# A change to a kernel

A Trainium2 kernel in raw Bass. Each change is traced through the code before it is run; then its result is given, and at the end why.

## The inputs

The reference program's inputs, by name, type and shape:

~~~text
x: float32 [128, 64, 128]
adj: int32 [128, 64, 64]
L0_gnn_W: float32 [128, 128]
L0_gnn_a: float32 [256, 1]
L0_ffn_Wg: float32 [8, 128]
L0_ffn_bg: float32 [8]
L0_ffn_W1: float32 [8, 512, 128]
L0_ffn_b1: float32 [8, 512]
L0_ffn_W2: float32 [8, 128, 512]
L0_ffn_b2: float32 [8, 128]
L1_gnn_weight: float32 [3, 128, 128]
L1_gnn_w_ih: float32 [384, 128]
L1_gnn_w_hh: float32 [384, 128]
L1_gnn_b_ih: float32 [384]
L1_gnn_b_hh: float32 [384]
L1_ffn_gate_w: float32 [128, 16]
L1_ffn_gate_b: float32 [16]
L1_ffn_w1: float32 [16, 128, 256]
L1_ffn_w2: float32 [16, 128, 256]
L1_ffn_w3: float32 [16, 256, 128]
~~~

## The kernel

This version passes the check below. Parts that the changes do not touch are left out, as marked.

~~~python
import concourse.bass as bass
from concourse import mybir
from contextlib import ExitStack
F32 = mybir.dt.float32
BF16 = mybir.dt.bfloat16
I32 = mybir.dt.int32
U32 = mybir.dt.uint32
ALU = mybir.AluOpType
ACT = mybir.ActivationFunctionType
AX = mybir.AxisListType
P = 128
GRAPHS, N, D = 128, 64, 128
TOKENS = GRAPHS * N
NT = TOKENS // P
G = 4
NG = NT // G
GN = G * P
PAIR = 2
UNROLL = 8
TURN = 4
# ... lines 21 to 24 left out
HELD = 4
FLIGHTS = 2 * UNROLL
DOUBLE = 2 * P
# ... lines 28 to 34 stand in the diff
E0, H0 = 8, 512
E1, H1 = 16, 256
TOPK = 2
LAYERS = 3
REGION = TOKENS + P
ROW = D + 1
class Steps:
    def __init__(self, sem, names):
        self.sem, self.names = sem, names.split()
    def upto(self, name, s):
        return s * len(self.names) + (self.names.index(name) + 1)
def wait(eng, steps, name, s):
    if type(s) is int and s < 0:
        return
    eng.wait_ge(steps.sem, steps.upto(name, s))
def alone(eng, c):
    eng.nop(nofuse=True)
# ... lines 52 to 69 left out
def program(nc, x, adj, gat_w, gat_wT, gat_a2, gate0_w, gate0_b, w1, b1, w2, b2,
            gnn_wT, w_ihT, w_hhT, b_ih, b_hh, gate1_w, gate1_b, w12, w3, out):
    with ExitStack() as ctx:
# ... lines 73 to 76 left out
        c.queue0 = nc.dram_tensor("queue0", (E0 * (REGION + P), ROW), F32, kind="Internal").ap()
# ... lines 78 to 80 left out
        c.x = sb("x_res", [P, NT, D])
        c.ident = sb("ident", [P, P])
        c.before = sb("before", [P, P], BF16)
# ... lines 84 to 86 left out
        c.carry = sb("carry", [P, E1])
# ... lines 88 to 108 left out
        c.landed = [[ctx.enter_context(nc.semaphore(f"landed{b}_{q}")) for q in range(SPREAD)] for b in range(TURN)]
# ... lines 110 to 116 left out
        c.rows = [sb(f"rows{q}", [P, TOPK, G, ROW]) for q in range(TURN)]
        c.slots = [sb(f"slots{q}", [P, TOPK, G], U32) for q in range(TURN)]
# ... lines 119 to 190 left out
    m.stats = sb(name + "_stats", [P, G, 6])
# ... lines 192 to 195 left out
    m.shift = sb(name + "_shift", [P, G])
# ... lines 197 to 204 left out
        last = v.bn_stats(m.stats[:, t, :], c.x[:, at.s * G + t, :])
    last.then_inc(V.sem, 1)
def statistics_2(v, c, m, V, at):
    wait(v, V, "stats", at.s)
    alone(v, c)
    for t in range(G):
        last = v.bn_aggr(m.mv[:, t, :], m.stats[:, t, :])
    last.then_inc(V.sem, 1)
def statistics_3(v, c, m, V, Gs, at):
    wait(v, V, "agg", at.s)
    wait(v, Gs, "shift", at.back(1))
    v.tensor_scalar(m.minus_mean[:], m.mv[:, :, 0], -1.0, None, ALU.mult)
    v.tensor_scalar(m.vare[:], m.mv[:, :, 1], EPS, None, ALU.add).then_inc(V.sem, 1)
def rstd_and_shift(pool, c, m, V, Gs, A, at):
    wait(pool, V, "vare", at.s)
    wait(pool, A, "normed", at.back(1))
    pool.tensor_tensor(m.rstd[:], m.vare[:], c.half_neg[:], ALU.pow).then_inc(Gs.sem, 1)
    wait(pool, Gs, "rstd", at.s)
    pool.tensor_tensor(m.shift[:], m.minus_mean[:], m.rstd[:], ALU.mult).then_inc(Gs.sem, 1)
def normalise(act, c, m, Gs, A, dst, at):
    wait(act, Gs, "shift", at.s)
    for t in range(G):
        last = act.activation(dst[:, t, 0:D], c.x[:, at.s * G + t, :], ACT.Identity,
                              bias=m.shift[:, t:t + 1], scale=m.rstd[:, t:t + 1])
# ... lines 229 to 238 left out
def route_best(v, c, r, V, at, experts_n):
    s, b = at.s, at.b
    wait(v, V, "scores", s)
    alone(v, c)
    for t in range(G):
        last = v.max(r.top[b][:, t, :], r.score[:, t, 0:experts_n])
# ... lines 245 to 248 left out
        last = v.max_index(r.where[:, t, :], r.top[b][:, t, :], r.score[:, t, 0:experts_n])
# ... lines 250 to 264 left out
def route_ranks(v, c, r, V, Q, at, experts_n):
    s, b = at.s, at.b
    carry = c.carry[:, 0:experts_n]
    wait(v, Q, "ranked", s)
    wait(v, V, "carried", at.back(1))
    v.tensor_tensor(r.rank[:], r.ps_rank[:, 0:G * experts_n].rearrange("p (t e) -> p t e", t=G),
                    carry[:, None, :].to_broadcast([P, G, experts_n]), ALU.add).then_inc(V.sem, 1)
    wait(v, V, "ranked", s)
    v.tensor_tensor(carry, r.ps_rank[:, G * experts_n:(G + 1) * experts_n], carry, ALU.add).then_inc(V.sem, 1)
    for k in range(TOPK):
        v.tensor_tensor(r.pick[k][:], r.hot[k][b][:], r.rank[:], ALU.mult).then_inc(r.picked, 1)
def route_slots(v, c, r, V, A, at):
# ... lines 277 to 281 left out
    v.tensor_copy(c.slots[s % TURN][:], r.slotf[:]).then_inc(V.sem, 1)
# ... lines 283 to 294 left out
def route_tensor(pe, c, r, V, VR, Q, at, experts_n):
    wait(pe, V, "both", at.s)
    wait(pe, VR, "carried", at.back(1))
# ... lines 298 to 305 left out
    r.score = sb(prefix + "score", [P, G, experts_n])
# ... lines 307 to 320 left out
    for one, before in zip(c.landed[q], c.landed_before[q]):
# ... lines 322 to 325 left out
def queue_rows(pool, c, queue, q, first=0, last=TOPK * G):
    for m in range(first, last):
        k, t = divmod(m, G)
        pool.indirect_dma_start(
            out=queue, out_offset=bass.IndirectOffsetOnAxis(ap=c.slots[q][:, k, t:t + 1], axis=0),
            in_=c.rows[q][:, k, t, :], in_offset=None).then_inc(c.landed[q][m % SPREAD], 16)
# ... lines 332 to 334 left out
    def sem(name):
        return ctx.enter_context(nc.semaphore(prefix + name))
# ... lines 337 to 407 left out
def table_of_rest_1(v, c, b, experts_n):
    v.tensor_copy(c.carry_i[0:1, 0:experts_n], c.carry[0:1, 0:experts_n]).then_inc(b.carry_made, 1)
# ... lines 410 to 444 left out
def load_pairs(nc, sp, c, queue, layer, experts_n, s):
    rows = nc.values_load_multi_w_load_instructions(
# ... lines 447 to 450 left out
def load_pair(sp, c, queue, layer, s, rows):
    for t in range(PAIR):
        sp.dma_start(c.xq[s % HELD][:, t, :], queue[bass.ds(rows[t], P), :]).then_inc(c.arrived[s % HELD], 16)
def begin_experts(nc, sp, c, b, queue, layer, experts_n, last):
    write_table(sp, c, b, 0, KNOWN // PACK)
    sp.wait_ge(b.written, 16 * 2)
    for q in range(TURN):
        wait_landed(sp, c, q, (last - q) // TURN + 1)
    for s in range(0, HELD, 2):
        first, second = load_pairs(nc, sp, c, queue, layer, experts_n, s)
# ... lines 461 to 472 left out
class TokenTables:
# ... lines 474 to 476 left out
        def sem(name):
            return c.semaphore("tt_" + name)
        n = self.n = experts_n
        self.batches = DOUBLES // FOUR
# ... lines 481 to 494 left out
        self.rows = sb("rows", [1, DOUBLES], I32)
# ... lines 496 to 517 left out
    def doubles_1(self, v, c):
        self.sum_counts(v, c, 0, DOUBLE.bit_length() - 1)
        v.tensor_tensor_scan(self.upto[:, 1:], self.unit[:], self.count[:], 0.0, ALU.mult, ALU.add)
        v.drain()
    def doubles_2(self, v, c):
        n = self.n
        v.tensor_tensor(self.open[:], self.upto[:], self.taken[:], ALU.subtract)
        v.tensor_tensor(self.base[:, 0:n], self.taken[:, 1:], self.upto[:, 0:n], ALU.subtract)
        v.drain()
        v.scalar_tensor_tensor(out=self.base[:, 0:n], in0=self.base[:, 0:n], scalar=float(DOUBLE),
                               in1=c.region[0:1, 0:n], op0=ALU.mult, op1=ALU.add)
        passed = self.passed[:, 0:FOUR, :]
        v.tensor_tensor(passed, self.open[:, None, 1:].to_broadcast([1, FOUR, n]),
                        bc(c.iota_single[0:1, 0:FOUR], n), ALU.is_le)
        v.scalar_tensor_tensor(out=self.taken[:], in0=self.taken[:], scalar=float(FOUR), in1=self.upto[:],
                               op0=ALU.add, op1=ALU.min)
        v.drain()
    def doubles_3(self, v, c, batch):
        n = self.n
        passed, weighed, row = self.passed[:, 0:FOUR, :], self.weighed[:, 0:FOUR, 0:n - 1], self.row[:, 0:FOUR]
        at = slice(batch * FOUR, (batch + 1) * FOUR)
        v.tensor_tensor(self.delta[:, 0:n - 1], self.base[:, 1:n], self.base[:, 0:n - 1], ALU.subtract)
        v.tensor_reduce(self.expert[:, 0:FOUR], passed, AX.X, ALU.add)
        v.drain()
        v.tensor_tensor(weighed, passed[:, :, 0:n - 1], self.delta[:, None, 0:n - 1].to_broadcast([1, FOUR, n - 1]),
                        ALU.mult)
        v.tensor_tensor(self.expert[:, 0:FOUR], self.expert[:, 0:FOUR], c.digit[0:1, :], ALU.mult)
        v.drain()
        v.tensor_reduce(row, weighed, AX.X, ALU.add)
        with self.exact():
            v.tensor_reduce(self.words[:, batch:batch + 1], self.expert[:, 0:FOUR], AX.X, ALU.add)
        v.drain()
        v.scalar_tensor_tensor(out=self.rows[:, at], in0=row, scalar=self.base[:, 0:1], in1=c.step_double[0:1, :],
                               op0=ALU.add, op1=ALU.add).then_inc(self.made, 1)
    def singles_1(self, v, c):
        n = self.n
        v.tensor_copy(c.carry_i[0:1, 0:n], c.carry[0:1, 0:n]).then_inc(self.carry_made, 1)
# ... lines 555 to 597 left out
class TileExperts:
    def __init__(self, nc, eng, tables):
        self.nc, self.eng, self.tables, self.words = nc, eng, tables, {}
    def __call__(self, slot, t):
        tables, tile = self.tables, slot.p if slot.double else (slot.p - DOUBLES) * PAIR + t
        key = (slot.double, tile // FOUR)
        if key not in self.words:
            if slot.double:
                self.eng.wait_ge(tables.made, tile // FOUR + 1)
            else:
                self.eng.wait_ge(tables.singles_made, 1)
# ... lines 609 to 613 left out
def gat_and_experts(nc, c, x, adj, gat_w, gat_wT, gat_a2, gate_w, gate_b, weights, small_weights, up_b, down_b):
    with ExitStack() as ctx:
# ... lines 616 to 619 left out
        def sem(name):
            return c.semaphore("a_" + name)
        def norm(name):
            m = Shared()
            m.stats, m.mv = sb(name + "_stats", [P, G, 6]), sb(name + "_mv", [P, G, 2])
            m.log, m.rstd, m.shift = (sb(name + n, [P, G]) for n in ("_log", "_rstd", "_shift"))
            return m
# ... lines 627 to 633 stand in the diff
        wT_sb = sb("wT", [D, D])
        a2_sb = sb("a2", [D, 2])
        wa_wide = [sb(f"wa{k}_wide", [D, N]) for k in range(2)]
        ident_b = sb("ident_b", [P, P], BF16)
        gw_sb = sb("gw", [D, E0])
        gb_sb = sb("gb", [P, E0])
        adj_sb = sb("adj", [P, NT, N], I32)
        neg = [sb(f"neg{b}", [P, G, N], BF16) for b in range(2)]
        norm1, norm2 = norm("norm1"), norm("norm2")
        xn = sb("xn", [P, G, D])
        xnT = sb("xnT", [P, GN])
# ... lines 645 to 647 left out
        pbd = sb("pbd", [P, G, P])
        rinv = sb("rinv", [P, G])
        pT = sb("pT", [P, GN])
# ... lines 651 to 654 left out
        rT = sb("rT", [P, GN])
        score = sb("score", [P, G, E0])
# ... lines 657 to 659 left out
        both = sb("both", [P, G + 1, E0], BF16)
        rank = sb("rank", [P, G, E0])
        pick = sb("pick", [P, TOPK, G, E0])
        slots, rows, xq = c.slots, c.rows, c.xq
# ... lines 664 to 668 left out
        ps_x, ps_y = (pb(name, [P, 512])[:, 0:DOUBLE] for name in ("ps_x", "ps_y"))
        ps_up = [pb(f"ps_up{b}", [P, 512]) for b in range(2)]
        ps_t = pb("ps_t", [P, GN])
# ... lines 672 to 679 stand in the diff
        loaded, next_loaded = sem("weights_loaded"), sem("next_weights_loaded")
        small_loaded, product_made = sem("small_weights_loaded"), sem("product_made")
        arrived = [sem(f"arrived{b}") for b in range(TURN)]
# ... lines 683 to 688 left out
        before = [[0] * UNROLL, c.sent_before[:]]
        sent_of = [16 * (pairs // UNROLL + (k < pairs % UNROLL)) for k in range(UNROLL)]
        VN1, VN2 = (Steps(sem(f"v_norm{k}"), "stats agg shift") for k in (1, 2))
        VM = Steps(sem("v_mask"), "neg")
        VA = Steps(sem("v_attend"), "lrelu max centred")
        VU = Steps(sem("v_update"), "rinv z xz x1")
        VS = Steps(sem("v_scores"), "scores ids top where hot both")
        VK = Steps(sem("v_ranks"), "ranked carried pick slots")
# ... lines 697 to 703 stand in the diff
            for kind, s in (("x", T), ("p", T), ("r", T - 1)):
                if 0 <= s < NG:
                    turn_of[kind, s] = len(turn_of)
        def group(s):
            return s if 0 <= s < NG else None
        def slot_of(p):
            return Slot(p) if 0 <= p < pairs else None
        def stages(T, j):
            p = FOUR * T + j - FIRST_SLOT
# ... lines 713 to 715 left out
        def _(sp):
            def load(s):
                sp.dma_start(c.x[:, s * G:(s + 1) * G, :],
                             x[s * GN:(s + 1) * GN, :].rearrange("(t p) d -> p t d", p=P)).then_inc(arrived[s % TURN], 16)
                sp.dma_start(adj_sb[:, s * G:(s + 1) * G, :],
                             adj[s * GN:(s + 1) * GN, :].rearrange("(t p) d -> p t d", p=P)).then_inc(arrived[s % TURN], 16)
# ... lines 722 to 726 left out
            for s in range(2, NG):
                load(s)
                sp.wait_ge(arrived[(s - 2) % TURN], 32 * ((s - 2) // TURN + 1))
# ... lines 730 to 738 left out
            for p in range(pairs):
                slot = Slot(p)
                if slot.double and p % FOUR == 0:
                    batch = p // FOUR
                    sp.wait_ge(tables.made, batch + 1)
                    for s in range(0 if batch == 0 else batch + 2, batch + 3):
                        wait_landed(sp, c, s % TURN, s // TURN + 1)
                    starts = values(tables.rows, p, FOUR, E0 * REGION - DOUBLE)
                if p == DOUBLES:
                    sp.wait_ge(tables.padded, 16 * (E0 + 1))
                    sp.wait_ge(tables.singles_made, 1)
# ... lines 750 to 763 left out
                if p == DOUBLES - 1:
                    sp.wait_ge(tables.carry_made, 1)
                    for one in range(E0):
                        pad_one(nc, sp, c, tables, c.queue0, one)
            sp.wait_ge(tables.real_made, 1)
            more = [sp.value_load(tables.real[0:1, tile:tile + 1], min_val=1, max_val=2) for tile in range(FLIGHTS)]
            for tile in range(FLIGHTS):
                k, t = divmod(tile, PAIR)
                sp.wait_ge(sent[t][k], more[tile] * 16 + (before[t][k] + 16 * (DOUBLES // UNROLL)))
                alone(sp, c)
            for at in (At(0, 0), At(0, 1)):
                load_group(sp, c, adj, at)
            for t in range(PAIR):
                for k in range(UNROLL):
                    sp.wait_ge(sent[t][k], before[t][k] + sent_of[k])
# ... lines 779 to 790 stand in the diff
                for t in range(PAIR):
                    pool.indirect_dma_start(
                        out=c.result0, out_offset=bass.IndirectOffsetOnAxis(ap=ids[slot.k][:, t, :].bitcast(U32), axis=0),
# ... lines 794 to 805 stand in the diff
            v.memset(eps[:], EPS)
            for b in range(2):
                v.memset(h[b][:, :, D:D + 1], 1.0)
# ... lines 809 to 811 left out
            tables.begin(v)
            v.memset(pbd[:], 0.0).then_inc(fixed, 1)
            v.wait_ge(c.constants_made, 1)
            v.tensor_copy(ident_b[:], c.ident[:])
            v.tensor_copy(c.carry[:], c.region[:, 0:E1]).then_inc(fixed, 1)
# ... lines 817 to 821 left out
            def stats(m, V, s):
                for t in range(G):
                    last = v.bn_stats(m.stats[:, t, :], c.x[:, s * G + t, :])
                last.then_inc(V.sem, 1)
            def aggregate(m, V, s):
                wait(v, V, "stats", s)
                alone(v, c)
                for t in range(G):
                    last = v.bn_aggr(m.mv[:, t, :], m.stats[:, t, :])
                last.then_inc(V.sem, 1)
            def shift(m, V, A, s):
                wait(v, A, "rstd", s)
                v.scalar_tensor_tensor(out=m.shift[:], in0=m.mv[:, :, 0], scalar=-1.0, in1=m.rstd[:],
                                       op0=ALU.mult, op1=ALU.mult).then_inc(V.sem, 1)
            def stats_1(s):
                v.wait_ge(arrived[s % TURN], 32 * (s // TURN + 1))
                alone(v, c)
                stats(norm1, VN1, s)
            def mask(s):
                wait(v, QX, "s", s - 2)
                v.tensor_scalar(neg[s % 2][:], adj_sb[:, s * G:(s + 1) * G, :], 0.0, NEG, ALU.is_le,
                                ALU.mult).then_inc(VM.sem, 1)
            def attend(s):
                wait(v, AE, "e", s)
                v.scalar_tensor_tensor(out=e[:], in0=e[:], scalar=0.2, in1=e[:], op0=ALU.mult,
                                       op1=ALU.max).then_inc(VA.sem, 1)
                wait(v, VA, "lrelu", s)
                v.tensor_reduce(rowmax[:], e[:], AX.X, ALU.max).then_inc(VA.sem, 1)
                wait(v, VA, "max", s)
                v.tensor_tensor(e[:], e[:], bc(rowmax[:], N), ALU.subtract).then_inc(VA.sem, 1)
            def mixed(s):
                wait(v, QA, "mixed", s)
                v.reciprocal(halves(rinv[:].unsqueeze(2)), half_o[:, :, :, D:D + 1]).then_inc(VU.sem, 1)
                wait(v, VU, "rinv", s)
                wait(v, AZ, "elu", s - 1)
                v.tensor_tensor(halves(z[:]), half_o[:, :, :, 0:D], halves(bc(rinv[:], D)), ALU.mult).then_inc(VU.sem, 1)
            def update(s):
                xs = c.x[:, s * G:(s + 1) * G, :]
                wait(v, VU, "z", s)
                v.scalar_tensor_tensor(out=xz[:], in0=z[:], scalar=-1.0, in1=xs, op0=ALU.max, op1=ALU.add).then_inc(VU.sem, 1)
                wait(v, VU, "xz", s)
                wait(v, AZ, "elu", s)
# ... lines 864 to 870 stand in the diff
                wait(v, VS, "scores", s)
                alone(v, c)
                for t in range(G):
                    last = v.max(top[:, t, :], score[:, t, :])
                last.then_inc(VS.sem, 1)
                wait(v, VS, "top", s)
                alone(v, c)
                for t in range(G):
                    last = v.max_index(where[:, t, :], top[:, t, :], score[:, t, :])
                last.then_inc(VS.sem, 1)
                v.tensor_tensor(c.gap[:, s * G:(s + 1) * G], top[:, :, 1], top[:, :, 0], ALU.subtract)
                wait(v, VS, "where", s)
                v.tensor_tensor(hot[:], c.iota_e[:, None, None, 0:E0].to_broadcast([P, TOPK, G, E0]),
                                bc(where[:, :, 0:TOPK].rearrange("p t k -> p k t"), E0), ALU.is_equal).then_inc(VS.sem, 1)
# ... lines 885 to 891 stand in the diff
                                carry[:, None, :].to_broadcast([P, G, E0]), ALU.add).then_inc(VK.sem, 1)
                wait(v, VK, "ranked", s)
                v.tensor_tensor(carry, ranks_ps[:, G * E0:(G + 1) * E0], carry, ALU.add).then_inc(VK.sem, 1)
                v.tensor_tensor(pick[:], hot[:], rank[:, None, :, :].to_broadcast([P, TOPK, G, E0]),
                                ALU.mult).then_inc(VK.sem, 1)
                wait(v, VK, "pick", s)
                with nc.allow_low_precision(reason="one term of each sum is not zero, a whole number"):
                    v.tensor_reduce(slots[s % TURN][:], pick[:], AX.X, ALU.add).then_inc(VK.sem, 1)
# ... lines 900 to 943 left out
            stats_1(0)
            aggregate(norm1, VN1, 0)
            copy_products()
            mask(0)
            shift(norm1, VN1, AN1, 0)
# ... lines 949 to 954 stand in the diff
                if now:
                    begin(now)
                rest(at_up, at_down)
                if before_g is not None:
                    update(before_g)
                if T == NG + 2:
                    tables.singles_1(v, c)
                now, at_up, at_down = stages(T, 1)
                if g is not None:
                    attend(g)
                if now:
                    begin(now)
                if two_back is not None:
                    place(two_back)
                rest(at_up, at_down)
# ... lines 970 to 975 stand in the diff
                if before_g is not None:
                    shift(norm2, VN2, AN2, before_g)
                if now:
                    begin(now)
                if next_g is not None:
                    stats_1(next_g)
                    aggregate(norm1, VN1, next_g)
                rest(at_up, at_down)
                if next_g is not None:
                    mask(next_g)
# ... lines 986 to 993 stand in the diff
                if g is not None:
                    mixed(g)
# ... lines 996 to 1005 stand in the diff
                    v.tensor_scalar(c.den[:], c.gap[:], 1.0, None, ALU.add)
                    v.drain()
# ... lines 1008 to 1011 left out
        def _(act):
            expert_of = TileExperts(nc, act, tables)
# ... lines 1014 to 1017 left out
            def inverse_std(m, V, A, s):
                wait(act, V, "agg", s)
                act.activation(m.log[:], m.mv[:, :, 1], ACT.Ln, bias=eps[:]).then_inc(A.sem, 1)
                wait(act, A, "log", s)
                act.activation(m.rstd[:], m.log[:], ACT.Exp, scale=-0.5).then_inc(A.sem, 1)
# ... lines 1023 to 1027 left out
            def normalise_1(s):
                wait(act, VN1, "shift", s)
                if s:
                    act.wait_ge(turned, turn_of["x", s - 1] + 1)
                alone(act, c)
                normalise_to(xn, norm1, s).then_inc(AN1.sem, 1)
            def normalise_2(s):
                wait(act, VN2, "shift", s)
                if s >= TURN:
                    wait_landed(act, c, s % TURN, s // TURN)
                alone(act, c)
                normalise_to(rows[s % TURN][:, 0, :, :], norm2, s).then_inc(AN2.sem, 1)
            def copy_turned(kind, s, dst):
                act.wait_ge(turned, turn_of[kind, s] + 1)
                act.activation(dst[:], ps_t[:], ACT.Copy).then_inc(turned_out, 1)
            def copy_rows(s):
                wait(act, AN2, "normed", s)
                act.activation(rows[s % TURN][:, 1, :, 0:D], rows[s % TURN][:, 0, :, 0:D], ACT.Copy).then_inc(AC.sem, 1)
            def copy_e(s):
                wait(act, QX, "s", s)
                act.activation(e[:], ps_s[:, 0:G * N].rearrange("p (t n) -> p t n", t=G), ACT.Copy).then_inc(AE.sem, 1)
            def copy_h(s):
                wait(act, QX, "h", s)
                wait(act, QA, "mixed", s - 2)
                act.activation(h[s % 2][:, :, 0:D], ps_h.rearrange("p (t d) -> p t d", t=G), ACT.Copy,
                               bias=-1.0).then_inc(AH.sem, 1)
            def exps(s):
                wait(act, VA, "centred", s)
                if s:
                    act.wait_ge(turned, turn_of["p", s - 1] + 1)
                alone(act, c)
                for q in range(2):
                    cells = slice(q * N, (q + 1) * N)
                    last = act.activation(pbd[cells, :, q * N:(q + 1) * N], e[cells, :, :], ACT.Exp)
                last.then_inc(AA.sem, 1)
            def elus(s):
                wait(act, VU, "z", s)
                wait(act, VU, "x1", s - 1)
                act.activation(elu[:], z[:], ACT.Exp, bias=1.0).then_inc(AZ.sem, 1)
# ... lines 1067 to 1078 left out
                                          ACT.Relu, bias=up_b[:, bass.ds(expert_of(slot, 0) * chunks + q, 1)])
                last.then_inc(hT_act, 1)
            inverse_std(norm1, VN1, AN1, 0)
# ... lines 1082 to 1087 stand in the diff
                if now:
                    turn_out(now)
                if at_up:
                    relu(at_up)
                now, at_up, _ = stages(T, 1)
                if g is not None:
                    copy_e(g)
                if now:
                    turn_out(now)
                if g is not None:
                    copy_h(g)
# ... lines 1099 to 1128 left out
                if T == NG + 1:
# ... lines 1130 to 1132 left out
                    wait(act, VS, "both", NG - 1)
                    act.activation(c.gap[:], c.gap[:], ACT.Exp).then_inc(c.prob_step, 1)
        @block.tensor
        def _(pe):
            expert_of = TileExperts(nc, pe, tables)
# ... lines 1138 to 1141 left out
            def turn_in(kind, s, tile):
                pe.wait_ge(turned_out, turn_of[kind, s])
                for t in range(G):
                    last = pe.transpose(ps_t[:, t * P:(t + 1) * P], tile[:, t, :], c.ident[:])
# ... lines 1146 to 1164 stand in the diff
                    pe.matmul(ps_s[q * N:(q + 1) * N, 0:G * N], wa_wide[1][:],
                              xnT[:].rearrange("p (t q n) -> p t q n", t=G, q=2)[:, :, q, :], start=True, stop=False)
                for q in range(2):
                    for t in range(G):
                        pe.matmul(ps_s[q * N:(q + 1) * N, t * N:(t + 1) * N],
# ... lines 1170 to 1178 stand in the diff
                                     c.ones[:], both[:, u:u + 1, :].to_broadcast([P, G - u, E0]),
                                     start=False, stop=(u == G - 1))
                last.then_inc(QK.sem, 1)
# ... lines 1182 to 1188 stand in the diff
                last.then_inc(QA.sem, 1)
            def expert_slot(now, at_up, at_down):
                if now:
# ... lines 1192 to 1217 left out
                if at_down:
# ... lines 1219 to 1221 left out
                    for t in range(PAIR):
                        for q in range(chunks):
                            first = q * DOUBLE + t * P if at_down.double else t * wide + q * P
                            last = pe.matmul(ps_y[:, t * D:(t + 1) * D], hT[at_down.b][:, first:first + P],
                                             down[:, bass.ds(expert_of(at_down, t) * wide + q * P, P)],
                                             start=(q == 0), stop=(q == chunks - 1))
# ... lines 1228 to 1233 stand in the diff
                if two_back is not None:
                    score_rows(two_back)
                expert_slot(*stages(T, 0))
                if g is not None:
                    project(g)
                if two_back is not None:
                    rank_rows(two_back)
                expert_slot(*stages(T, 1))
                if g is not None:
                    wait(pe, AA, "exp", g)
                    turn_in("p", g, pbd)
                expert_slot(*stages(T, 2))
                if g is not None:
                    mix(g)
                if before_g is not None:
                    wait(pe, AN2, "normed", before_g)
                    turn_in("r", before_g, rows[before_g % TURN][:, 0, :, 0:D])
                if T == NG + 1:
                    pe.wait_ge(small_loaded, 16 * len(small_weights))
                    pe.wait_ge(turned_out, len(turn_of))
                    wait(pe, VK, "carried", NG - 1)
# ... lines 1255 to 1265 left out
def gru_and_routing(nc, c, adj, weights, table):
    pairs, layers = NG // 2, LAYERS
    with ExitStack() as ctx:
# ... lines 1269 to 1272 left out
        def sem(name):
            return c.semaphore("g_" + name)
# ... lines 1275 to 1279 left out
        xn = [sb(f"xn{b}", [P, G, D]) for b in two]
# ... lines 1281 to 1287 left out
        rT = sb("rT", [P, GN])
# ... lines 1289 to 1301 left out
        VR = Steps(sem("v_run"), "reset cand diff scaled state")
        VH = Steps(sem("v_head"), "add0 x2")
        VN = Steps(sem("v_head_norm"), "stats agg vare")
        VE = Steps(sem("v_edges"), "edges")
        QH, AH, GH = Steps(sem("q_head"), "turned"), Steps(sem("a_head"), "state"), Steps(sem("g_head"), "rstd shift")
        AN = Steps(sem("a_head_norm"), "normed")
        VT = Steps(sem("v_tail"), "x3 stats agg vare ids")
        VS = Steps(sem("v_scores"), "scores top where wheref hot0 hot1 both")
        VK = Steps(sem("v_ranks"), "ranked carried slot0 slot1 slots gap")
        QT1, QT2, QT3, QT4 = (Steps(sem(f"q_tail{k}"), n) for k, n in enumerate(("back", "turned", "scored", "ranked")))
        AT0, AT1 = Steps(sem("a_tail_norm"), "normed"), Steps(sem("a_tail_rows"), "rT rows_copied")
        AT2 = Steps(sem("a_tail_probs"), "p0 p1")
        GT = Steps(sem("g_tail"), "rstd shift")
# ... lines 1315 to 1323 left out
        def after(eng, s, u, back=0):
# ... lines 1325 to 1331 left out
        def group(n, b):
            return At(n, b)
        @block.sync
        def _(sp):
# ... lines 1336 to 1349 left out
            sp.wait_ge(next_loaded, 16 * NG * len(weights))
            begin_experts(nc, sp, c, table, c.queue1, 1, E1, NG - 5)
        @block.gpsimd
        def _(pool):
            def rows_of(group, m, tick=None, u=None, back=0):
                if group < 0:
                    return
                if m == 0:
                    wait(pool, VK, "slots", group)
                    wait(pool, AT1, "rows_copied", group)
# ... lines 1360 to 1394 left out
        def _(pe):
            def run(n, l, b, inside=None):
# ... lines 1397 to 1400 left out
                if l == 0:
                    wait(pe, AN, "normed", at.s)
# ... lines 1403 to 1410 left out
                tokens = tok[b] if l else xn[b]
                for t in range(G):
                    last = pe.matmul(ps_n[b][:, t * P:(t + 1) * P], tokens[:, t, :], edges[b][:, t, :],
                                     start=True, stop=True)
                last.then_inc(s_agged, 1)
# ... lines 1416 to 1426 stand in the diff
                pe.matmul(ps_n[b][:], c.w_agg[:, l, 2 * D:3 * D], agg[b][:], start=True,
                          stop=True).then_inc(s_gates, 1)
            def head(at):
                wait(pe, AN, "normed", at.s)
                wait(pe, AH, "state", at.s - 1)
                for t in range(G):
                    last = pe.transpose(ps_m[:, t * P:(t + 1) * P], xn[at.b][:, t, :], c.ident[:])
# ... lines 1434 to 1440 left out
            def tail_turn(at):
                wait(pe, AT0, "normed", at.s)
# ... lines 1443 to 1445 left out
            def tail_score(at):
                wait(pe, AT1, "rT", at.s)
# ... lines 1448 to 1451 left out
            def body(n, has_head, has_run, has_tail):
                pa = [group(n - 1, b) for b in two] if has_tail else None
# ... lines 1454 to 1456 left out
                if has_tail:
                    if has_run:
                        wait(pe, AH, "state", At(n, 1).s)
                    wait(pe, AT1, "rT", pa[0].s - 1)
# ... lines 1461 to 1463 left out
                if has_tail:
                    wait(pe, VT, "x3", pa[0].s)
                    tail_back(n, 1)
                def first_turn():
                    wait(pe, VK, "carried", pa[0].s - 1)
# ... lines 1469 to 1473 left out
                if has_tail:
                    tail_score(pa[0])
                    wait(pe, VT, "x3", pa[1].s)
# ... lines 1477 to 1479 left out
                if has_tail:
                    tail_rank(pa[0])
                    if not has_run:
                        wait(pe, VK, "carried", pa[0].s)
# ... lines 1484 to 1486 left out
                if has_head:
                    if has_tail:
                        wait(pe, AT1, "rT", pa[1].s)
# ... lines 1490 to 1500 left out
        def _(act):
# ... lines 1502 to 1521 left out
            def tail_rows(at):
                wait(act, QT2, "turned", at.s)
                wait(act, QT3, "scored", at.back(1))
                act.activation(rT[:], ps_rows[at.b][:], ACT.Copy).then_inc(AT1.sem, 1)
                rows = c.rows[at.s % TURN]
                act.activation(rows[:, 1, :, 0:D], rows[:, 0, :, 0:D], ACT.Copy).then_inc(AT1.sem, 1)
            def tail_probs(at):
                wait(act, VK, "gap", at.s)
# ... lines 1530 to 1534 left out
            def norm_tail(at):
                if at.s >= TURN:
                    wait_landed(act, c, at.s % TURN, at.s // TURN)
                normalise(act, c, tail_norm, GT, AT0, c.rows[at.s % TURN][:, 0, :, :], at)
            def norm_head(at):
# ... lines 1540 to 1542 left out
                normalise(act, c, head_norm, GH, AN, xn[at.b], at)
            def body(n, has_head, has_run, has_tail):
                pa = [group(n - 1, b) for b in two] if has_tail else None
                nx = [group(n + 1, b) for b in two] if has_head else None
                order = [(l, b) for l in range(layers) for b in two]
                for k, (l, b) in enumerate(order):
                    if has_run and l:
                        tok_out(n, l, b)
                    before = (n, *order[k - 1]) if k else (n - 1, *order[-1])
                    if has_run if k else has_tail:
# ... lines 1553 to 1558 stand in the diff
                        head(group(n, 1))
                    if has_run if k else has_tail:
                        new_out(*before)
                    if k == 1 and has_tail and (type(n) is not int or n >= 2):
# ... lines 1563 to 1570 stand in the diff
                        tail_probs(pa[0])
                    if has_run:
                        gate_r(n, l, b)
                    if k == 5 and has_tail and has_head:
                        tail_probs(pa[0])
                if not has_run and not has_head:
                    tail_probs(pa[1])
# ... lines 1578 to 1581 left out
        def _(v):
# ... lines 1583 to 1591 left out
            def gates_2(n, l, b):
# ... lines 1593 to 1598 left out
                if l == layers - 1:
                    if type(n) is not int or n >= 1:
                        wait(v, QT1, "back", group(n - 1, b).s)
# ... lines 1602 to 1612 left out
            def make_edges(at):
                v.wait_ge(arrived[at.b], 32 * at.half + 32)
                for q in two:
                    rows = slice(q * N, (q + 1) * N)
# ... lines 1617 to 1626 left out
            def tail_ids(at):
                if at.s >= TURN:
                    wait_landed(v, c, at.s % TURN, at.s // TURN)
                v.tensor_copy(c.rows[at.s % TURN][:, :, :, D:ROW].bitcast(I32),
                              c.ids[:, :, at.s * G:(at.s + 1) * G].unsqueeze(3)).then_inc(VT.sem, 1)
            def body(n, has_head, has_run, has_tail):
                pa = [group(n - 1, b) for b in two] if has_tail else None
                nx = [group(n + 1, b) for b in two] if has_head else None
                for k, (l, b) in enumerate([(l, b) for l in range(layers) for b in two]):
# ... lines 1636 to 1661 left out
                    if k == 2 and n == pairs - 1:
                        wait(v, VK, "carried", NG - 5)
# ... lines 1664 to 1668 left out
class Pair:
# ... lines 1670 to 1674 left out
    def first(self, n):
        return type(self.i) is int and self.s < n
def experts(nc, c, layer, queue, result, experts_n, chunks, up, down, up_b, down_b, table, late, next_adj, finish):
    pairs = tiles_of(experts_n) // PAIR
# ... lines 1679 to 1681 left out
    with ExitStack() as ctx:
# ... lines 1683 to 1686 left out
        def sem(name):
            return c.semaphore(f"e{layer}_" + name)
# ... lines 1689 to 1696 left out
        ps_h = [pb(f"ps_h{b}", [P, PAIR, wide]) for b in range(2)]
        ps_y = [pb(f"ps_y{b}", [P, 512]) for b in range(2)]
# ... lines 1699 to 1702 left out
        before = [[c.landed_before[k // SPREAD][k % SPREAD] for k in range(UNROLL)], c.sent_before[:]]
# ... lines 1704 to 1736 left out
        def _(sp):
            more = []
            for s in range(HELD, pairs, 2):
# ... lines 1740 to 1745 left out
                rows = load_pairs(nc, sp, c, queue, layer, experts_n, s)
# ... lines 1747 to 1830 left out
        def _(act):
# ... lines 1832 to 1848 left out
            def silu_body(now, at_up, at_down, expert_of):
                if now:
                    turned_out(now)
                if at_up:
                    act.wait_ge(h_made, at_up.done())
                    act.activation(gate[at_up.k % 4][:], ps_h[at_up.k % 2][:, :, 0:H1], ACT.Silu).then_inc(gate_made, 1)
# ... lines 1855 to 1930 left out
class Finish:
    def __init__(self, nc, ctx, c, out, y):
        def sem(name):
            return ctx.enter_context(nc.semaphore("o_" + name))
# ... lines 1935 to 1938 left out
    def move(self, sp):
# ... lines 1940 to 1953 left out
        sp.wait_ge(self.stored, 16 * NG)
# ... lines 1955 to 2014 left out
~~~

## The check

Each version is built for the chip and then run in the instruction-level simulator with its race detector on. The run must end, and the outputs must be finite and agree with the reference within bounds. A version can fail by a data race, a semaphore race, a deadlock, NaN or inf, wrong values, a read of memory that it has not written, or a refusal by the build. The simulator fills memory that was never written with NaN and refuses most reads of bytes that still belong to an earlier tile.

## Change 1, to the kernel above

~~~diff
--- before.py
+++ after.py
@@ -28,7 +28,8 @@
 FOUR = 4
 DOUBLES = 56
 SINGLES = 24
-FIRST_SLOT = 22
+FIRST_SLOT = 21
+EARLY = 5
 OUT_BUFFERS = 8
 NEG = -float(1 << 55)
 EPS = 1e-5
@@ -627,7 +628,7 @@
         (up, _), (down, _) = weights
         chunks, wide = H0 // P, H0
         pairs = DOUBLES + SINGLES // PAIR
-        turns = (pairs + 2 + FIRST_SLOT) // FOUR
+        turns = -(-(pairs + 2 + FIRST_SLOT) // FOUR)
         tables = TokenTables(nc, ctx, c, E0)
         tables.exact = lambda: nc.allow_low_precision(reason="whole numbers, below two to the twentieth")
         w_sb = sb("w", [D, D])
@@ -672,8 +673,10 @@
         ps_s = pb("ps_s", [P, 512])
         ps_o = pb("ps_o", [P, 2, GN])
         ps_h = ps_o[:, 0, :]
-        scores_ps = ps_o[:, 0, 0:G * E0]
-        ranks_ps = ps_o[:, 1, 0:(G + 1) * E0]
+        def scores_at(s):
+            return ps_y[:, 0:G * E0] if s + 2 < EARLY else ps_o[:, 0, 0:G * E0]
+        def ranks_at(s):
+            return ps_y[:, G * E0:G * E0 + (G + 1) * E0] if s + 2 < EARLY else ps_o[:, 1, 0:(G + 1) * E0]
         half_o = ps_o[:, :, 0:2 * (D + 1)].rearrange("p b (j d) -> p b j d", j=2)
         def halves(ap):
             return ap.rearrange("p (b j) d -> p b j d", b=2)
@@ -697,7 +700,7 @@
         AN1, AN2 = (Steps(sem(f"a_norm{k}"), "log rstd normed") for k in (1, 2))
         AH, AE = Steps(sem("a_h"), "h"), Steps(sem("a_scores"), "e")
         AA, AZ, AC = Steps(sem("a_attend"), "exp"), Steps(sem("a_elu"), "elu"), Steps(sem("a_rows"), "rows")
-        QX, QA = Steps(sem("q_project"), "h s"), Steps(sem("q_attend"), "mixed")
+        QX, QA = Steps(sem("q_project"), "s h"), Steps(sem("q_attend"), "mixed")
         QR, QK = Steps(sem("q_route"), "scored"), Steps(sem("q_ranks"), "ranked")
         turn_of = {}
         for T in range(NG + 1):
@@ -779,12 +782,11 @@
         @block.gpsimd
         def _(pool):
             make_constants(pool, c)
-            def send_rows(s, first):
-                if first == 0:
-                    wait(pool, VK, "slots", s)
-                    wait(pool, AC, "rows", s)
-                    alone(pool, c)
-                queue_rows(pool, c, c.queue0, s % TURN, first, first + 2)
+            def send_rows(s):
+                wait(pool, VK, "slots", s)
+                wait(pool, AC, "rows", s)
+                alone(pool, c)
+                queue_rows(pool, c, c.queue0, s % TURN)
             def send_results(slot):
                 pool.wait_ge(y_copied, slot.p + 1)
                 alone(pool, c)
@@ -794,12 +796,11 @@
                         in_=y[slot.k][:, t, :], in_offset=None).then_inc(sent[t][slot.k], 16)
             for T in range(turns):
                 for j in range(FOUR):
-                    s = group(T - 2 if j else T - 3)
-                    if s is not None:
-                        send_rows(s, 2 * (j - 1) if j else 6)
                     at_down = stages(T, j)[2]
                     if at_down:
                         send_results(at_down)
+                    if j == 1 and group(T - 2) is not None:
+                        send_rows(T - 2)
         @block.vector
         def _(v):
             expert_of = TileExperts(nc, v, tables)
@@ -864,7 +865,7 @@
                 v.scalar_tensor_tensor(out=xs, in0=elu[:], scalar=1.0, in1=xz[:], op0=ALU.min, op1=ALU.add).then_inc(VU.sem, 1)
             def route(s):
                 wait(v, QR, "scored", s)
-                v.tensor_tensor(score[:], scores_ps.rearrange("p (t e) -> p t e", t=G),
+                v.tensor_tensor(score[:], scores_at(s).rearrange("p (t e) -> p t e", t=G),
                                 gb_sb[:, None, :].to_broadcast([P, G, E0]), ALU.add).then_inc(VS.sem, 1)
                 v.tensor_copy(rows[s % TURN][:, :, :, D:ROW].bitcast(I32),
                               c.ids[:, :, s * G:(s + 1) * G].unsqueeze(3)).then_inc(VS.sem, 1)
@@ -885,7 +886,7 @@
                 wait(v, VS, "hot", s)
                 v.tensor_tensor(both[:, 0:G, :], hot[:, 0, :, :], hot[:, 1, :, :], ALU.add).then_inc(VS.sem, 1)
             def place(s):
-                carry = c.carry[:, 0:E0]
+                carry, ranks_ps = c.carry[:, 0:E0], ranks_at(s)
                 wait(v, QK, "ranked", s)
                 wait(v, VK, "carried", s - 1)
                 v.tensor_tensor(rank[:], ranks_ps[:, 0:G * E0].rearrange("p (t e) -> p t e", t=G),
@@ -949,6 +950,30 @@
             for T in range(turns):
                 g, before_g, two_back, next_g = group(T), group(T - 1), group(T - 2), group(T + 1)
                 batch = T - 4
+                if T < EARLY:
+                    stats_1(next_g)
+                    aggregate(norm1, VN1, next_g)
+                    if before_g is not None:
+                        update(before_g)
+                    shift(norm1, VN1, AN1, next_g)
+                    if before_g is not None:
+                        stats(norm2, VN2, before_g)
+                        aggregate(norm2, VN2, before_g)
+                    mask(next_g)
+                    attend(g)
+                    if before_g is not None:
+                        shift(norm2, VN2, AN2, before_g)
+                    if two_back is not None:
+                        route(two_back)
+                    mixed(g)
+                    if two_back is not None:
+                        place(two_back)
+                    if batch == 0:
+                        wait(v, VK, "carried", batch + 2)
+                        tables.doubles_1(v, c)
+                        tables.doubles_2(v, c)
+                        tables.doubles_3(v, c, batch)
+                    continue
                 now, at_up, at_down = stages(T, 0)
                 if two_back is not None:
                     route(two_back)
@@ -970,6 +995,9 @@
                 if before_g is not None:
                     stats(norm2, VN2, before_g)
                     aggregate(norm2, VN2, before_g)
+                if 0 <= batch < tables.batches:
+                    wait(v, VK, "carried", batch + 2)
+                    tables.doubles_1(v, c)
                 if T == NG + 2:
                     tables.singles_2(v, c)
                 now, at_up, at_down = stages(T, 2)
@@ -986,8 +1014,7 @@
                 if T == NG + 2:
                     tables.singles_3(v, c)
                 if 0 <= batch < tables.batches:
-                    wait(v, VK, "carried", batch + 2)
-                    tables.doubles_1(v, c)
+                    tables.doubles_2(v, c)
                 now, at_up, at_down = stages(T, 3)
                 if next_g is not None:
                     shift(norm1, VN1, AN1, next_g)
@@ -996,10 +1023,8 @@
                 if now:
                     begin(now)
                 if 0 <= batch < tables.batches:
-                    tables.doubles_2(v, c)
+                    tables.doubles_3(v, c, batch)
                 rest(at_up, at_down)
-                if 0 <= batch < tables.batches:
-                    tables.doubles_3(v, c, batch)
                 if T == NG + 2:
                     tables.real_tiles(v, c)
                     v.wait_ge(c.prob_step, 1)
@@ -1082,6 +1107,22 @@
             normalise_1(0)
             for T in range(turns):
                 g, before_g, next_g = group(T), group(T - 1), group(T + 1)
+                if T < EARLY:
+                    copy_turned("x", g, xnT)
+                    inverse_std(norm1, VN1, AN1, next_g)
+                    normalise_1(next_g)
+                    if before_g is not None:
+                        inverse_std(norm2, VN2, AN2, before_g)
+                    copy_e(g)
+                    exps(g)
+                    copy_h(g)
+                    copy_turned("p", g, pT)
+                    if before_g is not None:
+                        normalise_2(before_g)
+                        copy_turned("r", before_g, rT)
+                        copy_rows(before_g)
+                    elus(g)
+                    continue
                 now, at_up, _ = stages(T, 0)
                 if g is not None:
                     copy_turned("x", g, xnT)
@@ -1146,19 +1187,17 @@
                 last.then_inc(turned, 1)
             def score_rows(s):
                 pe.wait_ge(turned_out, turn_of["r", s] + 1)
-                wait(pe, VU, "z", min(s + 1, NG - 1))
+                if s + 2 < EARLY:
+                    wait(pe, VK, "carried", s - 1)
+                else:
+                    wait(pe, VU, "z", min(s + 1, NG - 1))
+                scores_ps = scores_at(s)
                 for t in range(G):
                     last = pe.matmul(scores_ps[:, t * E0:(t + 1) * E0], rT[:, t * P:(t + 1) * P], gw_sb[:],
                                      start=True, stop=True)
                 last.then_inc(QR.sem, 1)
             def project(s):
                 pe.wait_ge(turned_out, turn_of["x", s] + 1)
-                wait(pe, VU, "z", s - 1)
-                wait(pe, VS, "scores", s - 2)
-                for t in range(G):
-                    last = pe.matmul(ps_h[:, t * D:(t + 1) * D], xnT[:, t * P:(t + 1) * P], w_sb[:],
-                                     start=True, stop=True)
-                last.then_inc(QX.sem, 1)
                 wait(pe, VM, "neg", s)
                 wait(pe, AE, "e", s - 1)
                 for q in range(2):
@@ -1170,9 +1209,17 @@
                                   xnT[:, t * P + q * N:t * P + (q + 1) * N], wa_wide[0][:], start=False, stop=False)
                 pe.matmul(ps_s[:, 0:G * N], ident_b[:], neg[s % 2][:].rearrange("p t n -> p (t n)"),
                           start=False, stop=True).then_inc(QX.sem, 1)
+                wait(pe, VU, "z", s - 1)
+                if s >= EARLY:
+                    wait(pe, VS, "scores", s - 2)
+                for t in range(G):
+                    last = pe.matmul(ps_h[:, t * D:(t + 1) * D], xnT[:, t * P:(t + 1) * P], w_sb[:],
+                                     start=True, stop=True)
+                last.then_inc(QX.sem, 1)
             def rank_rows(s):
                 wait(pe, VS, "both", s)
                 wait(pe, VK, "carried", s - 1)
+                ranks_ps = ranks_at(s)
                 pe.matmul(ranks_ps, c.before[:], both[:].rearrange("p t e -> p (t e)"), start=True, stop=False)
                 for u in range(G):
                     last = pe.matmul(ranks_ps[:, (u + 1) * E0:(G + 1) * E0].rearrange("p (t e) -> p t e", e=E0),
@@ -1182,7 +1229,8 @@
             def mix(s):
                 pe.wait_ge(turned_out, turn_of["p", s] + 1)
                 wait(pe, AH, "h", s)
-                wait(pe, VK, "carried", s - 2)
+                if s >= EARLY:
+                    wait(pe, VK, "carried", s - 2)
                 for t in range(G):
                     last = pe.matmul(half_o[:, t // 2, t % 2, :], pT[:, t * P:(t + 1) * P], h[s % 2][:, t, :],
                                      start=True, stop=True)
@@ -1228,6 +1276,21 @@
                     last.then_inc(y_made, 1)
             for T in range(turns):
                 g, before_g, two_back = group(T), group(T - 1), group(T - 2)
+                if T < EARLY:
+                    wait(pe, AN1, "normed", g)
+                    turn_in("x", g, xn)
+                    project(g)
+                    wait(pe, AA, "exp", g)
+                    turn_in("p", g, pbd)
+                    if two_back is not None:
+                        score_rows(two_back)
+                    mix(g)
+                    if before_g is not None:
+                        wait(pe, AN2, "normed", before_g)
+                        turn_in("r", before_g, rows[before_g % TURN][:, 0, :, 0:D])
+                    if two_back is not None:
+                        rank_rows(two_back)
+                    continue
                 if g is not None:
                     wait(pe, AN1, "normed", g)
                     turn_in("x", g, xn)
@@ -1416,11 +1479,13 @@
                 if l == 0:
                     wait(pe, AH, "state", at.s)
                     pe.matmul(ps_hn[b][:], c.w_hh[:, 2 * D:3 * D], h[:], start=True, stop=True)
-                if inside:
+                if inside and l == 0:
                     inside()
                 after(pe, s_z, u, 1)
                 pe.matmul(ps_r[:], c.w_hh[:, 0:D], h[:], start=True, stop=False)
                 pe.matmul(ps_z[:], c.w_hh[:, D:2 * D], h[:], start=True, stop=False)
+                if inside and l:
+                    inside()
                 after(pe, s_aggT, u)
                 pe.matmul(ps_r[:], c.w_agg[:, l, 0:D], agg[b][:], start=False, stop=True)
                 pe.matmul(ps_z[:], c.w_agg[:, l, D:2 * D], agg[b][:], start=False, stop=True)
@@ -1553,6 +1618,8 @@
                         gate_z(*before)
                     if k == 5 and has_head and has_run:
                         head(nx[0])
+                    if k == 2 and has_tail:
+                        norm_tail(pa[0])
                     if has_run:
                         agg_out(n, l, b)
                     if k == 0 and has_run:
@@ -1563,8 +1630,8 @@
                         tail_probs(group(n - 2, 1))
                     if k in (2, 3) and has_tail:
                         tail_rows(pa[k - 2])
-                    if k in (1, 2) and has_tail:
-                        norm_tail(pa[k - 1])
+                    if k == 2 and has_tail:
+                        norm_tail(pa[1])
                     if k in (4, 5) and has_head:
                         norm_head(nx[k - 4])
                     if k == 5 and has_tail and not has_head:
~~~

### Trace

1. The hunks in order.
- Constants: `FIRST_SLOT` 22 to 21, new `EARLY = 5`.
- `turns` is rounded up.
- `scores_at`/`ranks_at` use the `ps_y` bank for s ≤ 2 and `ps_o` afterwards.
- `QX` steps become "s h".
- The gpsimd side sends all eight row sets of a group at j == 1.
- `route` and `place` read through the new functions.
- Vector has an early loop body for T = 0..4, and the `doubles_*` calls move.
- Scalar has an early body.
- Tensor has changed waits in `score_rows`, `project`, `mix`, a reordered `project`, and an early body.
- In the GRU, `inside` moves for l > 0, and `norm_tail(pa[0])` moves from k = 1 to k = 2.

2. Counts. TOKENS = 8192, NT = 64, NG = 16, pairs = 56 + 12 = 68. turns = ceil((68+2+21)/4) = ceil(91/4) = 23. At T = 4, j = 3, p = 16+3-21 = -2, so the early `continue` skips no slot. Slot 0 starts at T = 5, j = 1. The last p is 88+3-21 = 70, enough for slot 67 two stages later. Closed.

3. Tables. Batch 0 is made at T = 4 and slot 0 is used at T = 5. Batch b is made at T = 4+b, j = 3, and slot 4b begins at T = 5+b, j = 1. The last batch, 13, runs at T = 17; `place(15)` stands in stage 1 and `doubles_1` after it, so `wait(v, VK, "carried", 15)` is already posted by its own engine. Each `doubles_*` part ends in a drain before the next one reads. Slot 56 begins at 4T+j = 77, that is T = 19, after the singles work of T = 18. Closed.

4. `ps_y` shared early. Scores use columns 0..31, ranks 32..71, all in one bank. Does the tensor engine write scores(s) while Vector reads ranks(s-1)? `wait(pe, VK, "carried", s - 1)` closes it. rank_rows(s) waits for "both", later than "scores", so scores(s) is already read. The rank accumulation is contiguous on the queue, so no other `start=True` clears its bits midway. First expert write to `ps_y`: at T = 5, `rank_rows(3)` waits for carried 2 before `expert_slot(*stages(T, 1))`, so place(2) has finished. Closed.

5. The `ps_o` switch. score_rows(3) at T = 5 waits for z 4. project(5) waits for z 4 and scores 3, and mix(5) for carried 3. Below 5, `ps_o` carries no scores, so the dropped waits had nothing to protect. project(s) still waits for z(s-1), and mix(s) for AH "h". Closed.

6. `QX`. The `ps_s` group increments first and `ps_h` second, which agrees with "s h". `copy_e` precedes `copy_h` in both bodies. Closed.

7. Early turns. `turn_of` numbers x(T), p(T), r(T-1); the tensor and scalar early bodies use that order. `rT` is overwritten only after turn_in r(T-1), which follows score_rows(T-2) on the tensor queue, where matmuls complete in program order by the Trainium skill's TensorE page. `xnT` and `pT` go likewise. Closed.

8. Deadlock at T = 2. Tensor: project(2) needs neg 2 (mask at T = 1) and z 1 (T = 1). Exp 2 needs centred 2, from `attend(2)`. That needs e, which scalar gives after normalise_1(3) and inverse_std(norm2, 1). These need VN1 shift 3 and VN2 agg 1, both earlier on Vector. Then score_rows(0), mix(2), turn_in r(1) with normalise_2(1), after Vector's norm2 shift; then rank_rows(0), after `route(0)`. Vector takes route, mixed, place in that order. No cycle.

9. Reads and writes inside Vector's early body. At T = 1: `update(0)` ends with `v.scalar_tensor_tensor(out=xs, ...)`, incrementing VU "x1", where xs is `c.x[:, 0:4, :]`. Then `shift(norm1, VN1, AN1, 1)`: a wait on AN1 "rstd" 1 and one instruction that writes `norm1.shift`. Then `stats(norm2, VN2, 0)`, whose first instruction is `v.bn_stats(m.stats[:, t, :], c.x[:, s * G + t, :])`. Is there a wait on x1 before that read? `stats` is printed whole: loop, `bn_stats`, increment, and no wait. `update` is printed up to its last line, with `def route` directly below.

10. Could the AN1 wait carry the order? rstd 1 comes from `inverse_std(norm1, ..., 1)`, which waits for VN1 "agg" 1. That aggregate stands before `update(0)` on Vector. Scalar's work before it, copy_turned x(1), and at T = 0 elus(0), needs nothing of x1(0); `elus(1)`, which does wait for x1(0), comes at the end of scalar's turn. So rstd 1 can be posted before x1 is even issued. The norm1 shift posts VN1 "shift", but nothing on Vector waits for that before `bn_stats`.

11. Did the old order have such a wait? In the steady body `update(before_g)` comes in stage 0 and `stats(norm2, ...)` after `attend(g)`. `attend` waits for "lrelu" and "max", increments of Vector instructions issued after x1; that queue is FIFO by the Trainium skill's PSUM page, so those waits imply x1 is done. At T = 16, with g None, `place` supplies such waits ("ranked", "pick"). The early body moves `stats` ahead of `attend`, and these waits go with it.

12. Does one engine's issue order suffice? The Trainium skill's VectorE page says the pipeline flush between Vector operations does not make a same-engine read-after-write safe and that a semaphore is wanted. It also reports that one intervening operation removed the stale read on the chip, and there is one here, the norm1 shift. That measurement concerns silicon; for a detector that follows semaphores and drains it orders nothing. The kernel itself waits or drains before the printed Vector dependences, for example `wait(v, VU, "xz", s)`. The exposure recurs at T = 1, 2, 3, 4.

13. Other early Vector dependences. `aggregate` waits for "stats". `shift` reads mv behind A "rstd", which follows "agg". norm1's mv is overwritten after its shift had waited for rstd. z and elu have their VU and AZ waits. At T = 4 `wait(v, VK, "carried", 2)` precedes `doubles_1`. No second fault.

14. gpsimd. `send_rows(T-2)` needs slots and rows of T-2, from turns T and T-1; the results sent before it at T, j = 1 concern slot 4T-22 at most, of batch T-6. No cycle shows.

15. GRU. `norm_tail(pa[0])` now runs at k = 2 before `agg_out`, still before `tail_rows(pa[0])`. Which run carries `first_turn` is left out; if it were k = 1, the tensor engine could block scalar. The printed lines do not decide it.

16. Weighing. The early PSUM sharing closes at `wait(pe, VK, "carried", ...)`, and no printed deadlock appears. What stays open is the write of `c.x` by `update(before_g)` and its read by norm2's `bn_stats` with no wait between, first met at T = 1 on every schedule. The remaining doubt is whether the one instruction in between counts as order. The forecast is a data race on `c.x`.

Verdict before the run: it fails with a data race (chance of passing: 25 in 100).

### Result

The version failed with a data race.

~~~text
RaceCondition: Single-core race (core 0)
READ(x_res) without proper synchronization with prior op WRITE(x_res) which is DVE instruction #50, but this READ is only synchronized with DVE instructions through #49.
Prior Instruction I-2366 : DVE TensorScalarPtr wait:S[a_a_elu]>=1 out=[dt.float32@x_res_set:[[8192, 128], [1, 512]]] in=[dt.float32@a_elu_set:[[512, 128], [1, 512]], 1, dt.float32@a_xz_set:[[512, 128], [1, 512]]] op0=AluOpType.min reverse0=False op1=AluOpType.add reverse1=False apply_transpose=False is_tensor_scalar_addr=False is_scalar_tensor_tensor=True is_tensor_tensor_scan=False negate_second_output=False  update:S[a_v_update]++1
Current Instruction I-2369 : DVE BNStats out=[dt.float32@a_norm2_stats_set:[[24, 128], [1, 6]]] in=[dt.float32@x_res_set:[[8192, 128], [1, 128]]] 
  Fi
~~~

## Trying a fix

Steps 9 to 11 found this fault. I-2366 is Vector's x1 write, raising `a_v_update`; I-2369 is norm2's `bn_stats` reading `x_res`. That read is ordered only through #49, while the write is #50. Vector needs a wait on VU "x1" before `stats(norm2, VN2, before_g)`; keeping it there preserves the early order. The message's tail is cut.

~~~diff
--- before.py
+++ after.py
@@ -958,4 +958,6 @@
                     shift(norm1, VN1, AN1, next_g)
                     if before_g is not None:
+                        wait(v, VU, "x1", before_g)
+                        alone(v, c)
                         stats(norm2, VN2, before_g)
                         aggregate(norm2, VN2, before_g)
~~~

The wait asks for 4 * before_g + 4 increments of `a_v_update`, all posted by Vector instructions already issued, so no new cycle can form. `alone` follows the kernel's own form before such loops; the wait itself covers all four `bn_stats`. No count or space changes. The steady body keeps the waits of `attend` or `place`. What remains is a fault hidden behind the first one, likely in the moved table work or the GRU's `first_turn`, whose placement is left out. Chance of passing: 82 in 100.

The patched version passed the check.

The run confirms that the patch clears the reported race and, in this check, exposes no second fault; the patched version was not run on a chip. It cures the fault: `wait(v, VU, "x1", before_g)` supplies the completion order and keeps the early order of the change. It gives up only issuing norm2's `bn_stats` before x1 is complete.

## Why change 1 failed

The rule, from the message and the page that step 12 names, is that issue order on Vector does not make a read-after-write safe. Before the change `attend` or `place` stood between the two helpers, and its waits on later Vector increments covered "x1". Whether a chip would read stale data is unclear: the page measured that one intervening Vector operation removed the staleness, and one intervenes here.

The trace in hindsight. The forecast was right, by the real cause. Steps 9 to 12 decided it.

The code corrects steps 9, 10 and 3 in detail. At T = 1 `next_g` is 2, so in steps 9 and 10 the norm1 `shift`, the "rstd" it waits for and the "agg" behind that have index 2, not 1; the argument holds with that index. Step 3 says that each `doubles_*` part ends in a drain before the next one reads, but `doubles_3` ends in a `scalar_tensor_tensor` with `.then_inc(self.made, 1)`; this played no part in the failure.

Step 15 left the place of `first_turn` open because its lines are left out, and step 14 ended in "No cycle shows", which is less than a proof. The patched version's run shows no deadlock in this check for either doubt. It also bears out the early sharing of `ps_y` in step 4, the switch to `ps_o` in step 5 and the order in step 8, though no run tested those hunks alone. The doubt of steps 12 and 16, whether one intervening instruction counts as order, is settled for the detector: it does not. For the chip it stays open.

To carry over. When a Vector read is moved nearer to the Vector write of the same tile, check which wait formerly covered the pair; if it belonged to a block that now comes later, the read needs something else that covers the write, such as a wait on the write's own increment, a wait on the increment of a later Vector instruction, or a drain.
